# A change to a kernel

A Trainium2 kernel in Tile. Each change is traced through the code before it is run; then its result is given, and at the end why.

## The inputs

From the reference program:

~~~python
kernel_name = 'mk_flamingo_gated_d1_seqx_r2_6b4097'
~~~

The reference program's inputs, by name, type and shape:

~~~text
x: float32 [16, 224, 512]
ctx_768: float32 [16, 750, 384]
mask_BxS2_bk0: bool [16, 750]
g_xattn: float32 [1]
g_ffn: float32 [1]
L0_xattn_W_q: float32 [512, 512]
L0_xattn_W_k: float32 [384, 512]
L0_xattn_W_v: float32 [384, 512]
L0_xattn_W_o: float32 [512, 512]
L0_xattn_b_o: float32 [512]
L0_ffn_w1: float32 [2048, 512]
L0_ffn_b1: float32 [2048]
L0_ffn_w2: float32 [512, 2048]
L0_ffn_b2: float32 [512]
~~~

## The kernel

This version passes the check below. Parts that the changes do not touch are left out, as marked.

~~~python
from contextlib import ExitStack
import concourse.bass as bass
import concourse.tile as tile
from concourse import mybir
from concourse.masks import make_identity
from concourse._compat import with_exitstack
F32 = mybir.dt.float32
BF16 = mybir.dt.bfloat16
AF = mybir.ActivationFunctionType
ALU = mybir.AluOpType
AX = mybir.AxisListType
HEADS = 8
DH = 64
EPS = 1e-5
FMAX = 3.4028234663852886e38
RND = 12582912.0
GROUP = 4
CAPS = (192,) * 8 + (128,) * 8
F8 = mybir.dt.float8e4
def order_batches(ctx, tc, sh, mask, x, context):
    nc = tc.nc
    P = 128
    B, J = mask.shape
    S = x.shape[1]
    NJ = 6
    TJ = J // NJ
    const = sh.const
    sel = ctx.enter_context(tc.tile_pool(name="sel", bufs=1))
    ps = ctx.enter_context(tc.tile_pool(name="ps_sel", bufs=1, space=bass.MemoryType.PSUM))
    m8 = sel.tile([B, J], mask.dtype, name="m8")
    nc.sync.dma_start(m8, mask)
    m = sel.tile([B, J], BF16, name="m")
    def numbers(tile, pattern, base, step):
        nc.gpsimd.iota(
            tile, pattern=pattern, base=base, channel_multiplier=step, allow_small_or_imprecise_dtypes=True
        )
    number = sel.tile([B, 1], F32, name="number")
    numbers(number, [[0, 1]], 0, 1)
    across = sel.tile([B, B], F32, name="across")
    numbers(across, [[1, B]], 0, 0)
    number_of = sel.tile([B, P], F32, name="number_of")
    numbers(number_of, [[0, P]], 0, 1)
    spread_no = sel.tile([P, 4, 8], F32, name="spread_no")
    start = sel.tile([P, B], F32, name="start")
    numbers(start, [[-S, B]], 0, 0)
    at = sel.tile([P, 4, 8], F32, name="at_token")
    numbers(at, [[7 * P, 4], [P, 8]], 0, 1)
    def spread(dst, src, first, second):
        by4 = src.rearrange("p (g s) -> p g s", s=4)
        first.tensor_copy(
            dst.rearrange("p g (s two) -> p g s two", two=2), by4.unsqueeze(3).to_broadcast([P, 4, 4, 2])
        )
        first.tensor_copy(dst[96:128, :, 1:2], by4[96:128, :, 1:2])
        first.tensor_copy(dst[64:128, :, 3:4], by4[64:128, :, 2:3])
        second.tensor_copy(dst[32:64, :, 5:6], by4[32:64, :, 3:4])
        second.tensor_copy(dst[64:128, :, 5:6], by4[64:128, :, 3:4])
    spread(spread_no, start, nc.gpsimd, nc.gpsimd)
    nc.gpsimd.tensor_tensor(at, at, spread_no, ALU.add)
    tri = sel.tile([TJ, TJ], BF16, name="tri")
# ... lines 60 to 63 left out
    sh.one = one = const.tile([TJ, TJ], BF16, name="one")
    nc.gpsimd.memset(one, 1.0)
    cap = sel.tile([1, B], F32, name="cap")
    nc.gpsimd.memset(cap[:, :8], CAPS[0] + 0.5)
    nc.gpsimd.memset(cap[:, 8:], CAPS[8] + 0.5)
    kept = sel.tile([B, 1], F32, name="kept_of")
    nc.vector.tensor_reduce(kept, m8, AX.X, ALU.add)
    nc.gpsimd.tensor_copy(m, m8)
    key = sel.tile([B, 1], F32, name="key")
    nc.vector.scalar_tensor_tensor(key, kept, float(B), number, ALU.mult, ALU.add)
    diag = sel.tile([B, B], F32, name="diag")
    nc.vector.tensor_scalar(diag, sh.ident[:B, :B], key, None, ALU.mult)
    pk = ps.tile([B, B], F32, name="pk")
    nc.tensor.matmul(pk, lhsT=sh.ones[:B, :B], rhs=diag, start=True, stop=True)
    above = sel.tile([B, B], F32, name="above")
    nc.vector.tensor_scalar(above, pk, key, None, ALU.is_gt)
    rank = sel.tile([B, 1], F32, name="rank")
    nc.vector.tensor_reduce(rank, above, AX.X, ALU.add)
    perm = sel.tile([B, B], F32, name="perm")
    nc.vector.tensor_scalar(perm, across, rank, None, ALU.is_equal)
    kept_bc = sel.tile([B, P], F32, name="kept_bc")
    nc.vector.tensor_scalar(kept_bc, sh.ones[:B, :], kept, None, ALU.mult)
    perm16 = sel.tile([B, B], BF16, name="perm16")
    nc.gpsimd.tensor_copy(perm16, perm)
    po = ps.tile([P, 2, B], F32, name="po")
    nc.tensor.matmul(po[:, 0, :], lhsT=kept_bc, rhs=perm, start=True, stop=True)
    nc.tensor.matmul(po[:, 1, :], lhsT=number_of, rhs=perm, start=True, stop=True)
    pm = ps.tile([P, NJ, B], F32, name="pm")
    for n in range(NJ):
        nc.tensor.matmul(pm[:TJ, n, :], lhsT=m[:, n * TJ : (n + 1) * TJ], rhs=perm16, start=True, stop=True)
    mT = sel.tile([TJ, NJ, B], BF16, name="mT")
    nc.scalar.copy(mT, pm[:TJ])
    pc = ps.tile([P, NJ, B], F32, name="pc")
    nc.tensor.matmul(pc[:TJ], lhsT=tri, rhs=mT, start=True, stop=False)
    for k in range(1, NJ):
        nc.tensor.matmul(pc[:TJ, k:, :], lhsT=one, rhs=mT[:, : NJ - k, :], start=False, stop=(k == NJ - 1))
    sh.upto = const.tile([TJ, NJ, B], F32, name="upto")
    nc.scalar.copy(sh.upto, pc[:TJ])
    sh.slots = const.tile([P, 2, B], F32, name="slots")
    nc.vector.tensor_copy(sh.slots, po)
    odd = sel.tile([1, 2, B], F32, name="odd")
    nc.vector.tensor_tensor(odd[:, 0, :], sh.slots[0:1, 0, :], cap, ALU.is_gt)
    nc.vector.tensor_scalar(odd[:, 1, :], sh.slots[0:1, 0, :], 0.5, None, ALU.is_lt)
    odds = sel.tile([1, 1], F32, name="odds")
    nc.vector.tensor_reduce(odds, odd, AX.XY, ALU.add)
    n_odd = const.tile([1, 1], mybir.dt.int32, name="n_odd")
    nc.vector.tensor_copy(n_odd, odds)
    where = sel.tile([P, 4, 8], F32, name="where")
    spread(where, sh.slots[:, 1, :], nc.vector, nc.gpsimd)
    sh.token = const.tile([P, 4, 8], mybir.dt.int32, name="token")
# ... lines 114 to 121 left out
    sh.n_odd = nc.values_load(n_odd[0:1, 0:1], min_val=0, max_val=2 * B)
# ... lines 123 to 125 left out
def flamingo_gated_kernel(
# ... lines 127 to 135 left out
    w_v: bass.AP,
    w_o: bass.AP,
    b_o: bass.AP,
    w1: bass.AP,
# ... lines 140 to 143 left out
):
    nc = tc.nc
    P = 128
    D = x.shape[2]
    C = context.shape[2]
    FF = w1.shape[0]
    ND, NC, NF = D // P, C // P, FF // P
    sh = Shared()
    sh.FF, sh.D = FF, D
    sh.const = const = ctx.enter_context(tc.tile_pool(name="const", bufs=1))
    sh.w1_dram, sh.w2_dram = w1, w2
    sh.ident = const.tile([P, P], F32, name="ident")
    sh.ident16 = const.tile([P, P], BF16, name="ident16")
    sh.ones = const.tile([P, P], F32, name="ones")
    sh.mhalf = const.tile([P, 2], F32, name="mhalf")
    sh.wk = const.tile([P, NC, D], F32, name="wk_sb")
    sh.wv = const.tile([P, NC, D], F32, name="wv_sb")
    sh.wq = const.tile([P, ND, D], F32, name="wq_sb")
    sh.wo = const.tile([P, ND, D], F32, name="wo_sb")
    sh.w1T = const.tile([P, ND, FF], F8, name="w1T")
    sh.w2T = const.tile([P, NF, D], F8, name="w2T")
    sh.bo = const.tile([P, D], F32, name="bo_bc")
    sh.b1 = const.tile([P, FF], F32, name="b1_bc")
    sh.b2 = const.tile([P, D], F32, name="b2_bc")
    sh.tgates = const.tile([P, 2], F32, name="tgates")
    gates = const.tile([P, 2], F32, name="gates")
    nc.gpsimd.memset(sh.ones, 1.0)
    make_identity(nc, sh.ident)
    with ExitStack() as stage:
        order_batches(stage, tc, sh, mask, x, context)
    nc.vector.tensor_copy(sh.ident16, sh.ident)
    nc.gpsimd.memset(sh.mhalf, -0.5)
    nc.sync.dma_start(sh.wq, w_q.rearrange("(c p) i -> p c i", p=P))
    nc.sync.dma_start(sh.wk, w_k.rearrange("(c p) i -> p c i", p=P))
    nc.sync.dma_start(sh.wv, w_v.rearrange("(c p) i -> p c i", p=P))
    nc.sync.dma_start(gates[:, 0:1], g_xattn.partition_broadcast(P))
    nc.sync.dma_start(gates[:, 1:2], g_ffn.partition_broadcast(P))
    nc.scalar.activation(sh.tgates, gates, AF.Tanh)
    def late_loads():
        nc.sync.dma_start(sh.bo, b_o.partition_broadcast(P))
        nc.sync.dma_start(sh.b2, b2.partition_broadcast(P))
        nc.sync.dma_start(sh.wo, w_o.rearrange("(c p) i -> p c i", p=P))
        nc.sync.dma_start(sh.b1, b1.partition_broadcast(P))
    with tc.If(sh.n_odd == 0) as few:
        with ExitStack() as stage:
            compact_path(stage, tc, sh, x, context, out, late_loads)
    with few.Else():
        with ExitStack() as stage:
            late_loads()
            dense_path(stage, tc, sh, x, context, mask, out)
def ternary_weights(tc, sh, gen, evict):
    nc = tc.nc
    P = 128
    FF, D = sh.FF, sh.D
    w1, w2, w1T, w2T, ones, ident16, const = sh.w1_dram, sh.w2_dram, sh.w1T, sh.w2T, sh.ones, sh.ident16, sh.const
    inv_sw = []
    with tc.tile_pool(name="prep", bufs=2) as prep:
        NPC = 4
        W = FF * D // P // NPC
        for wi, wsrc in enumerate((w1, w2)):
            raws = []
            sums = const.tile([P, NPC], F32, name=f"wsums_{wi}")
            for k in range(NPC):
                raw = prep.tile([P, W], F32, tag="raw", name=f"raw_{wi}_{k}", bufs=6)
                rows = wsrc.shape[0] // NPC
                nc.sync.dma_start(
                    raw.rearrange("p (a d) -> p a d", d=wsrc.shape[1]),
                    wsrc[k * rows : (k + 1) * rows, :].rearrange("(a p) d -> p a d", p=P),
                )
                nc.vector.tensor_reduce(
                    sums[:, k : k + 1], raw, AX.X, ALU.add, apply_absolute_value=True
                )
                raws.append(raw)
            tot = const.tile([P, 1], F32, name=f"wtot_{wi}")
            nc.vector.tensor_reduce(tot, sums, AX.X, ALU.add)
            pt = gen([P, 1], F32, f"wtotp_{wi}")
            nc.tensor.matmul(pt, lhsT=ones, rhs=tot, start=True, stop=True)
            mean = const.tile([P, 1], F32, name=f"wmean_{wi}")
            nc.vector.tensor_scalar(mean, pt, 1.0 / (FF * D), 1e-5, ALU.mult, ALU.max)
            sw = const.tile([P, 1], F32, name=f"sw_{wi}")
            nc.vector.reciprocal(sw, mean)
            isw = const.tile([P, 1], F32, name=f"isw_{wi}")
            nc.vector.reciprocal(isw, sw)
            inv_sw.append(isw)
            for k in range(NPC):
                raw = raws[k]
                nc.vector.tensor_scalar(raw, raw, sw, -1.0, ALU.mult, ALU.max)
                nc.vector.tensor_scalar(raw, raw, 1.0, RND, ALU.min, ALU.add)
                wq16 = prep.tile([P, W], BF16, tag="wq16", name=f"wq16_{wi}_{k}")
                nc.scalar.activation(wq16, raw, AF.Copy, bias=-RND)
                if wi == 0:
                    for half in range(2):
                        pt = gen([P, 2, 4, P], BF16, f"w1p_{k}_{half}")
                        for dd in range(2):
                            for a in range(4):
                                at = a * D + (2 * half + dd) * P
                                nc.tensor.transpose(pt[:, dd, a, :], wq16[:, at : at + P], ident16)
                        evict(
                            w1T[:, 2 * half : 2 * half + 2, k * 4 * P : (k + 1) * 4 * P],
                            pt.rearrange("p d a f -> p d (a f)"),
                        )
                else:
                    for half in range(2):
                        pt = gen([P, 8, P], BF16, f"w2p_{k}_{half}")
                        for f in range(8):
                            at = (8 * half + f) * P
                            nc.tensor.transpose(pt[:, f, :], wq16[:, at : at + P], ident16)
                        evict(w2T[:, 8 * half : 8 * half + 8, k * P : (k + 1) * P], pt)
    return inv_sw
def dense_path(ctx, tc, sh, x, context, mask, out):
    nc = tc.nc
    P = 128
    B, S, D = x.shape
    _, J, C = context.shape
    FF = sh.FF
    NQ = 2
    TQ = S // NQ
    NJ = 6
    TJ = J // NJ
    JH = J // 2
    ND = D // P
    NC = C // P
    NF = FF // P
    NP = HEADS // 2
    NB = 512
    ident, ident16, mhalf = sh.ident, sh.ident16, sh.mhalf
    wk_sb, wv_sb, wq_sb, wo_sb, w1T, w2T = sh.wk, sh.wv, sh.wq, sh.wo, sh.w1T, sh.w2T
    bo_bc, b1_bc, b2_bc, tgates = sh.bo, sh.b1, sh.b2, sh.tgates
    bo_bc, b1_bc, b2_bc, tgates = bo_bc[:TQ], b1_bc[:TQ], b2_bc[:TQ], tgates[:TQ]
    pa = ctx.enter_context(tc.tile_pool(name="pa", bufs=1))
    ps_sim = ctx.enter_context(tc.tile_pool(name="ps_sim", bufs=2, space=bass.MemoryType.PSUM))
    ps_gen = ctx.enter_context(tc.tile_pool(name="ps_gen", bufs=3, space=bass.MemoryType.PSUM))
    ps_av = ctx.enter_context(tc.tile_pool(name="ps_av", bufs=1, space=bass.MemoryType.PSUM))
    turn = [0]
    def evict(dst, src):
        turn[0] += 1
        kind = {"saturate": False} if dst.dtype == F8 else {}
        if turn[0] % 2:
            nc.vector.tensor_copy(dst, src, **kind)
        else:
            nc.scalar.copy(dst, src, **kind)
    def gen(shape, dtype, name):
        return ps_gen.tile(shape, dtype, tag="gen", name=name)
    def load_context(b):
        ctx_sb = pa.tile([TJ, NJ, C], F32, tag="ctx", name=f"ctx_{b}")
        nc.sync.dma_start(ctx_sb, context[b].rearrange("(n p) c -> p n c", p=TJ))
        return ctx_sb
    ctx0 = load_context(0)
    live = {}
    def steps_context(b, ctx_sb=None):
        st = live.setdefault(b, {})
        def load():
            st["ctx"] = ctx_sb if ctx_sb is not None else load_context(b)
            st["ctxT"] = pa.tile([P, NC, J], F32, tag="ctxT", name=f"ctxT_{b}")
            st["kT"] = pa.tile([P, NP, J], F32, tag="kv", name=f"kT_{b}", bufs=3)
        def trans(c, h):
            pt = gen([P, JH], F32, f"ctxp_{b}_{c}_{h}")
            for n in range(3):
                nc.tensor.transpose(
                    pt[:, n * TJ : (n + 1) * TJ],
                    st["ctx"][:, 3 * h + n, c * P : (c + 1) * P],
                    ident[:TJ, :TJ],
                )
            evict(st["ctxT"][:, c, h * JH : (h + 1) * JH], pt)
        def keys(p, h):
            pk = gen([P, JH], F32, f"kp_{b}_{p}_{h}")
            for c in range(NC):
                nc.tensor.matmul(
                    pk,
                    lhsT=wk_sb[:, c, p * P : (p + 1) * P],
                    rhs=st["ctxT"][:, c, h * JH : (h + 1) * JH],
                    start=(c == 0),
                    stop=(c == NC - 1),
                )
            evict(st["kT"][:, p, h * JH : (h + 1) * JH], pk)
        steps = [load]
        steps += [lambda c=c, h=h: trans(c, h) for h in range(2) for c in range(NC)]
        steps += [lambda p=p, h=h: keys(p, h) for p in range(NP) for h in range(2)]
        return steps
    def values(b):
        st = live[b]
        v_sb = pa.tile([TJ, NJ, D], F32, tag="kv", name=f"v_{b}", bufs=3)
        for n in range(NJ):
            pv = gen([TJ, D], F32, f"vp_{b}_{n}")
            for c in range(NC):
                nc.tensor.matmul(
                    pv,
                    lhsT=st["ctxT"][:, c, n * TJ : (n + 1) * TJ],
                    rhs=wv_sb[:, c, :],
                    start=(c == 0),
                    stop=(c == NC - 1),
                )
            evict(v_sb[:, n, :], pv)
        st["v"] = v_sb
    for step in steps_context(0, ctx0):
        step()
    values(0)
    inv_sw = ternary_weights(tc, sh, gen, evict)
    pb = ctx.enter_context(tc.tile_pool(name="pb", bufs=1))
    def small(name, n=1):
        return pb.tile([TQ, n], F32, tag=f"s{n}", name=name, bufs=24 if n == 1 else 4)
    def rsqrt_into(dst, src, scale):
        nc.gpsimd.tensor_scalar(dst, src, scale, EPS, ALU.mult, ALU.add)
        nc.gpsimd.tensor_tensor(dst, dst, mhalf[:TQ, 0:1], ALU.pow)
    def layernorm(dst, src, name):
        stats = small(f"bs_{name}", 6)
        nc.vector.bn_stats(stats, src)
        mv = small(f"mv_{name}", 2)
        nc.vector.bn_aggr(mv, stats)
        rstd = small(f"rs_{name}")
        rsqrt_into(rstd, mv[:, 1:2], 1.0)
        nc.vector.tensor_scalar(dst, src, mv[:, 0:1], rstd, ALU.subtract, ALU.mult)
    def row(name):
        return pb.tile([TQ, D], F32, tag="row", name=name, bufs=4)
    def steps_query(b):
        st = live.setdefault(b, {})
        def load():
            st["y"] = []
            for q in range(NQ):
                y = pb.tile([TQ, D], F32, tag="y", name=f"y_{b}_{q}", bufs=2 * GROUP + 2)
                nc.sync.dma_start(y, x[b, q * TQ : (q + 1) * TQ, :])
                st["y"].append(y)
            mb = pb.tile([TQ, J], F32, tag="mask", name=f"mask_{b}", bufs=2)
            nc.gpsimd.dma_start(mb, mask[b].partition_broadcast(TQ))
            nc.gpsimd.tensor_scalar(mb, mb, -1.0, FMAX, ALU.add, ALU.mult)
            st["mask"] = mb
            st["qT"] = pb.tile([P, NP, S], F32, tag="qT", name=f"qT_{b}", bufs=2)
            st["xn"] = []
        def norm(q):
            xn = row(f"xn_{b}_{q}")
            layernorm(xn, st["y"][q], f"x_{b}_{q}")
            st["xn"].append(xn)
        def trans(q):
            if q == 0:
                st["xnT"] = pb.tile([P, ND, S], F32, tag="xnT", name=f"xnT_{b}", bufs=1)
            pt = gen([P, ND, TQ], F32, f"xnp_{b}_{q}")
            for d in range(ND):
                nc.tensor.transpose(
                    pt[:, d, :], st["xn"][q][:, d * P : (d + 1) * P], ident[:TQ, :TQ]
                )
            evict(st["xnT"][:, :, q * TQ : (q + 1) * TQ], pt)
        def query(p):
            pq = gen([P, S], F32, f"qp_{b}_{p}")
            for d in range(ND):
                nc.tensor.matmul(
                    pq,
                    lhsT=wq_sb[:, d, p * P : (p + 1) * P],
                    rhs=st["xnT"][:, d, :],
                    start=(d == 0),
                    stop=(d == ND - 1),
                )
            nc.scalar.mul(st["qT"][:, p, :], pq, DH**-0.5)
        steps = [load]
        steps += [lambda q=q: norm(q) for q in range(NQ)]
        steps += [lambda q=q: trans(q) for q in range(NQ)]
        steps += [lambda p=p: query(p) for p in range(NP)]
        return steps
    def scores(b, q, p):
        st = live[b]
        sims = [
            ps_sim.tile([TQ, 2, NB], F32, tag="sim", name=f"sim_{b}_{q}_{p}_{j}") for j in range(2)
        ]
        for h in range(2):
            for j in range(2):
                nc.tensor.matmul(
                    sims[j][:, h, :JH],
                    lhsT=st["qT"][j * DH : (j + 1) * DH, p, q * TQ : (q + 1) * TQ],
                    rhs=st["kT"][j * DH : (j + 1) * DH, p, h * JH : (h + 1) * JH],
                    start=True,
                    stop=True,
                )
        if p == 0:
            st["sum", q] = pb.tile([TQ, HEADS], F32, tag="sum", name=f"sum_{b}_{q}", bufs=3)
        probs = []
        for j in range(2):
            pr = pb.tile([TQ, J], F32, tag="p", name=f"p_{b}_{q}_{p}_{j}", bufs=4)
            nmax = small(f"nm_{b}_{q}_{p}_{j}")
            nc.vector.tensor_tensor_reduce(
                out=pr.rearrange("t (h k) -> t h k", h=2),
                in0=sims[j][:, :, :JH],
                in1=st["mask"].rearrange("t (h k) -> t h k", h=2),
                scale=-1.0,
                scalar=FMAX,
                op0=ALU.add,
                op1=ALU.min,
                accum_out=nmax,
            )
            h = 2 * p + j
            nc.scalar.activation(
                pr, pr, AF.Exp, bias=nmax, scale=-1.0, accum_out=st["sum", q][:, h : h + 1]
            )
            probs.append(pr)
        return probs
    def weighted(b, q, p, probs):
        st = live[b]
        pT = []
        for g in range(3):
# ... lines 441 to 446 left out
            t = pb.tile([TJ, 4, TQ], F32, tag="pT", name=f"pT_{b}_{q}_{p}_{g}", bufs=4)
            evict(t, pt)
            pT.append(t)
        if p == 0:
            st["av", q] = ps_av.tile([TQ, D], F32, tag="av", name=f"av_{b}_{q}")
# ... lines 452 to 462 left out
        if p == NP - 1:
            rec = pb.tile([TQ, HEADS], F32, tag="sum", name=f"rec_{b}_{q}", bufs=3)
# ... lines 465 to 473 left out
    def project(b, q):
        st = live[b]
# ... lines 476 to 480 left out
        xoT = pb.tile([P, ND, TQ], F32, tag="pT", name=f"xoT_{b}_{q}", bufs=4)
# ... lines 482 to 506 left out
    def ffn_norm(b, q):
        nm = f"{b}_{q}"
        f = {}
        xn = row(f"fx_{nm}")
        layernorm(xn, live[b]["y"][q], f"f_{nm}")
        xq = pb.tile([TQ, D], BF16, tag="xq", name=f"xq_{nm}", bufs=2)
        r, sa, f["c1"] = quant_scales(xn, small(f"ss1_{nm}"), xq, D, inv_sw[0], f"1_{nm}")
        nc.vector.tensor_scalar(xn, xn, r, sa, ALU.mult, ALU.mult)
        nc.vector.tensor_scalar(xq, xn, RND, -RND, ALU.add, ALU.add)
        f["xq"] = xq
        return f
    def ffn_up(b, q, f):
# ... lines 519 to 522 left out
        xqT = pb.tile([P, ND, TQ], BF16, tag="xqT", name=f"xqT_{nm}", bufs=2)
        evict(xqT, pt)
        h = pa.tile([TQ, FF], F32, tag="kv", name=f"h_{nm}", bufs=3)
        for g in range(FF // (2 * NB)):
            ph = ps_sim.tile([TQ, 2, NB], F32, tag="sim", name=f"hp_{nm}_{g}")
            for i in range(2):
                at = (2 * g + i) * NB
                for d in range(ND):
# ... lines 531 to 536 left out
                    )
            cols = slice(2 * g * NB, 2 * (g + 1) * NB)
            nc.vector.scalar_tensor_tensor(
                h[:, cols], ph.rearrange("t i n -> t (i n)"), f["c1"], b1_bc[:, cols], ALU.mult, ALU.add
            )
        nc.scalar.activation(h, h, AF.Gelu)
        hq = pb.tile([TQ, FF], BF16, tag="hq", name=f"hq_{nm}", bufs=2)
# ... lines 544 to 548 left out
    def ffn_down(b, q, f):
        nm = f"{b}_{q}"
        hqT = pb.tile([P, NF, TQ], BF16, tag="hqT", name=f"hqT_{nm}", bufs=1)
        for g in range(NF // 8):
            pt = gen([P, 8, TQ], BF16, f"hqp_{nm}_{g}")
            for i in range(8):
                at = (8 * g + i) * P
                nc.tensor.transpose(pt[:, i, :], f["hq"][:, at : at + P], ident16[:TQ, :TQ])
            evict(hqT[:, 8 * g : 8 * g + 8, :], pt)
        po = gen([TQ, D], F32, f"fp_{nm}")
        for k in range(NF):
# ... lines 560 to 564 left out
        nc.vector.scalar_tensor_tensor(o, o, tgates[:, 1:2], live[b]["y"][q], ALU.mult, ALU.add)
        nc.sync.dma_start(out[b, q * TQ : (q + 1) * TQ, :], o)
    for step in steps_query(0):
        step()
    NU = NQ * NP
    for g0 in range(0, B, GROUP):
        batches = range(g0, g0 + GROUP)
        units = [(b, q, p) for b in batches for q in range(NQ) for p in range(NP)]
        probs = scores(*units[0])
        todo = []
        late = []
        for i, (b, q, p) in enumerate(units):
            if q == 0 and p == 0:
                if "v" not in live[b]:
                    values(b)
                todo = steps_context(b + 1) + steps_query(b + 1) if b + 1 < B else []
            u = q * NP + p
            n = -(-len(todo) // (NU - u))
            for step in todo[:n]:
                step()
            todo = todo[n:]
            after = scores(*units[i + 1]) if i + 1 < len(units) else None
            while late:
                project(*late.pop())
            weighted(b, q, p, probs)
            if p == NP - 1:
                late.append((b, q))
            probs = after
        while late:
            project(*late.pop())
        tiles = [(b, q) for b in batches for q in range(NQ)]
# ... lines 596 to 605 left out
def compact_path(ctx, tc, sh, x, context, out, late_loads):
    nc = tc.nc
    P = 128
    B, S, D = x.shape
    _, J, C = context.shape
    FF = sh.FF
    NQ = 2
    TQ = S // NQ
    NJ = 6
    TJ = J // NJ
    ND = D // P
    NC = C // P
    NF = FF // P
    NP = HEADS // 2
    NB = 512
    NTOK = B * S // P
    RING = 4 * S
# ... lines 623 to 626 left out
    pa = ctx.enter_context(tc.tile_pool(name="pa", bufs=1))
    ps_sim = ctx.enter_context(tc.tile_pool(name="ps_sim", bufs=2, space=bass.MemoryType.PSUM))
    ps_gen = ctx.enter_context(tc.tile_pool(name="ps_gen", bufs=4, space=bass.MemoryType.PSUM))
    load = {"v": 0.0, "s": 0.0}
    def evict(dst, src, cols):
        kind = {"saturate": False} if dst.dtype == F8 else {}
        v, s = 80 + 1.2 * cols, 90 + 1.0 * cols
        if load["v"] + v <= load["s"] + s:
            load["v"] += v
            nc.vector.tensor_copy(dst, src, **kind)
        else:
            load["s"] += s
            nc.scalar.copy(dst, src, **kind)
    def gen(shape, dtype, name):
        return ps_gen.tile(shape, dtype, tag="gen", name=name)
    def wide(shape, dtype, name):
        return ps_sim.tile(shape, dtype, tag="sim", name=name)
    def numbers(tile, pattern, base, step):
        nc.gpsimd.iota(
            tile, pattern=pattern, base=base, channel_multiplier=step, allow_small_or_imprecise_dtypes=True
        )
    def pow_half(dst):
        nc.gpsimd.tensor_tensor(dst, dst, sh.mhalf[:, : dst.shape[1]], ALU.pow)
    def small(name, n=2):
        return pa.tile([P, n], F32, tag=f"s{n}", name=name, bufs=24 if n == 2 else 6)
    def token(t):
        return sh.token[:, t // 7, t % 7 : t % 7 + 1]
    x_rows = x.rearrange("b s d -> (b s) d")
    out_rows = out.rearrange("b s d -> (b s) d")
    def fetch_x(dst, t):
        nc.gpsimd.indirect_dma_start(
            out=dst,
            out_offset=None,
            in_=x_rows,
            in_offset=bass.IndirectOffsetOnAxis(ap=token(t), axis=0),
            bounds_check=B * S - 1,
            oob_is_err=False,
        )
    place = pa.tile([P, 256], BF16, name="place")
    numbers(place[:, :192], [[1, 192]], 0, 0)
    numbers(place[:, 192:], [[1, 64]], 128, 0)
    place_f = pa.tile([TQ, 320], BF16, name="place_f")
    numbers(place_f[:, :192], [[1, 192]], 0, 0)
    numbers(place_f[:, 192:], [[1, P]], 0, 0)
    first = pa.tile([P, B], F32, name="first")
# ... lines 672 to 674 left out
    def select(s):
        st = live[s]
        nt = 2 if CAPS[s] > P else 1
        ind = pa.tile([TJ, NJ, 256], BF16, tag="ind", name=f"ind_{s}", bufs=1)
        for n in range(NJ):
# ... lines 680 to 693 left out
        keys = pa.tile([P, 2], I32, tag="keys", name=f"keys_{s}", bufs=3)
        nc.vector.tensor_scalar(
            keys[:, :nt], pi[:, :nt], float(J - 1), first[:, s : s + 1], ALU.min, ALU.add
        )
        st["keys"] = keys
        mb = pa.tile([TQ, 320], F32, tag="mask", name=f"mask_{s}", bufs=1)
        nm = 320 if nt > 1 else P
        nc.vector.tensor_scalar(
            mb[:, :nm], place_f[:, :nm], sh.slots[:TQ, 0, s : s + 1], -FMAX, ALU.is_ge, ALU.mult
        )
        st["mask"] = mb
    def gather(s):
        st = live[s]
        nt = 2 if CAPS[s] > P else 1
        kept = pa.tile([P, 2, C], F32, tag="ctx", name=f"ctx_{s}", bufs=2)
        for t in range(nt):
            nc.gpsimd.indirect_dma_start(
                out=kept[:, t, :],
                out_offset=None,
                in_=kctx,
                in_offset=bass.IndirectOffsetOnAxis(ap=st["keys"][:, t : t + 1], axis=0),
                bounds_check=B * J - 1,
                oob_is_err=False,
            )
        st["ctx"] = kept
    v_rest = []
    for i in range(2):
        t = pa.tile([P, NP, 2, DH], F32, name=f"v_rest_{i}")
        nc.gpsimd.memset(t, 0.0)
        v_rest.append(t)
    def context_pieces(s):
        st = live[s]
        cap = CAPS[s]
        nt = 2 if cap > P else 1
        def trans(c0, c1):
            if c0 == 0:
                st["ctxT"] = pa.tile([P, NC, 256], F32, tag="ctxT", name=f"ctxT_{s}", bufs=1)
                st["kT"] = pa.tile([P, NP, 320], F32, tag="kT", name=f"kT_{s}", bufs=2)
                st["v"] = pa.tile([P, D], F32, tag="v", name=f"v_{s}", bufs=2)
            pt = gen([P, c1 - c0, nt * P], F32, f"ctxp_{s}_{c0}")
            for c in range(c0, c1):
                for t in range(nt):
                    nc.tensor.transpose(
                        pt[:, c - c0, t * P : (t + 1) * P], st["ctx"][:, t, c * P : (c + 1) * P], ident
                    )
            evict(st["ctxT"][:, c0:c1, : nt * P], pt, (c1 - c0) * nt * P)
        def keys(p0):
            pk = gen([P, 2, cap], F32, f"kp_{s}_{p0}")
            for p in (p0, p0 + 1):
                for c in range(NC):
                    nc.tensor.matmul(
                        pk[:, p - p0, :],
                        lhsT=sh.wk[:, c, p * P : (p + 1) * P],
                        rhs=st["ctxT"][:, c, :cap],
                        start=(c == 0),
                        stop=(c == NC - 1),
                    )
            evict(st["kT"][:, p0 : p0 + 2, :cap], pk, 2 * cap)
            if cap > P:
                evict(st["kT"][DH:, p0 : p0 + 2, 192:], pk[DH:, :, :P], 2 * P)
        def values(t):
            pv = gen([P, D], F32, f"vp_{s}_{t}")
            for c in range(NC):
                nc.tensor.matmul(
                    pv,
                    lhsT=st["ctxT"][:, c, t * P : (t + 1) * P],
                    rhs=sh.wv[:, c, :],
                    start=(c == 0),
                    stop=(c == NC - 1),
                )
            if t == 0:
                evict(st["v"], pv, D)
            else:
                st["v_rest"] = v_rest[s % 2]
                by = pv.rearrange("p (i j d) -> p i j d", j=2, d=DH)
                for j in range(2):
                    rows = slice(j * DH, (j + 1) * DH)
                    evict(st["v_rest"][rows, :, j, :], by[rows, :, j, :], D // 2)
        pieces = [(0.5 * nt, lambda: trans(0, 2)), (0.3 * nt, lambda: trans(2, 3))]
        pieces += [(0.01 * cap, lambda p=p: keys(p)) for p in (0, 2)]
        pieces += [(2.6, lambda t=t: values(t)) for t in range(nt)]
        return pieces
    normed = {}
    def fetch(i):
        xp = pa.tile([P, 2, D], F32, tag="x", name=f"x_{i}", bufs=3)
        for k in range(2):
            fetch_x(xp[:, k, :], 2 * i + k)
        normed[i] = xp
    def norm(i, ks=(0, 1)):
        xp = normed[i]
        name = f"x{i}_{ks[0]}"
        part = slice(ks[0], ks[-1] + 1)
        mv = small(f"mv_{name}", 4).rearrange("p (k n) -> p k n", k=2)
        for k in ks:
            st = small(f"bs_{name}_{k}", 6)
            nc.vector.bn_stats(st, xp[:, k, :])
# ... lines 790 to 800 left out
    def slot_xnT(s):
        if "xnT" not in live[s]:
            live[s]["xnT"] = pa.tile([P, ND, S], F32, tag="xnT", name=f"xnT_{s}", bufs=2)
        return live[s]["xnT"]
    def turn(t):
# ... lines 806 to 809 left out
        while a < (t + 1) * P:
            s = a // S
            b = min((t + 1) * P, (s + 1) * S)
            evict(
                slot_xnT(s)[:, :, a - s * S : b - s * S],
                pt[:, :, a - t * P : b - t * P],
# ... lines 816 to 818 left out
    def query_pieces(s):
        st = live[s]
        def query(p):
            if p == 0:
                st["qT"] = pa.tile([P, NP, S], F32, tag="qT", name=f"qT_{s}", bufs=2)
            pq = gen([P, 2, S], F32, f"qp_{s}_{p}")
            for i in range(2):
                for d in range(ND):
# ... lines 827 to 832 left out
                    )
            evict(st["qT"][:, p : p + 2, :], pq, 2 * S)
        pieces = [(0.4, lambda t=t: turn(t)) for t in tiles_of(s)]
        pieces += [(3.0, lambda p=p: query(p)) for p in (0, 2)]
        return pieces
    def tiles_of(s):
        return range(-(-s * S // P), -(-(s + 1) * S // P))
    def norm_pieces(s):
        pieces = []
        for t in tiles_of(s):
            if t % 2 == 0:
                pieces.append((0.0, lambda t=t: norm(t // 2)))
                if t // 2 + 2 < NTOK // 2:
                    pieces.append((0.0, lambda t=t: fetch(t // 2 + 2)))
        return pieces
    UNITS = [(q, u) for u in range(2) for q in range(NQ)]
    def scores(s, n):
        st = live[s]
        cap = CAPS[s]
        q, u = UNITS[n]
        sim = wide([TQ, 2, 2, 256], F32, f"sim_{s}_{n}")
        begin = P if cap > P else 0
        for i in range(2):
            p = 2 * u + i
            for j in range(2):
                nc.tensor.matmul(
                    sim[:, j, i, :cap],
                    lhsT=st["qT"][j * DH : (j + 1) * DH, p, q * TQ : (q + 1) * TQ],
                    rhs=st["kT"][j * DH : (j + 1) * DH, p, j * begin : j * begin + cap],
                    start=True,
                    stop=True,
                )
        probs = pa.tile([TQ, 4, 192], F32, tag="p", name=f"p_{s}_{n}", bufs=3)
        total = small(f"sum_{s}_{n}", 4)
        for i in range(2):
            for j in range(2):
                h = 2 * i + j
                nmax = pa.tile([TQ, 1], F32, tag="nm", name=f"nm_{s}_{n}_{h}", bufs=12)
                nc.vector.tensor_tensor_reduce(
                    out=probs[:, h, :cap],
                    in0=sim[:, j, i, :cap],
                    in1=st["mask"][:, j * begin : j * begin + cap],
                    scale=-(DH**-0.5),
                    scalar=FMAX,
                    op0=ALU.add,
                    op1=ALU.min,
                    accum_out=nmax,
                )
                nc.scalar.activation(
                    probs[:, h, :cap],
                    probs[:, h, :cap],
                    AF.Exp,
                    bias=nmax,
                    scale=-1.0,
                    accum_out=total[:TQ, h : h + 1],
                )
        rec = small(f"rec_{s}_{n}", 4)
        nc.vector.reciprocal(rec[:TQ], total[:TQ])
        nc.gpsimd.tensor_tensor(
            probs[:, :, :cap],
            probs[:, :, :cap],
            rec[:TQ].unsqueeze(2).to_broadcast([TQ, 4, cap]),
            ALU.mult,
        )
        load["v"] += 4 * (150 + 1.05 * cap + 83) + 150
        load["s"] += 4 * (250 + 0.96 * cap + 187)
        st["p", n] = probs
    def turn_probs(s, n):
        st = live[s]
        q, u = UNITS[n]
        cols = slice(q * TQ, (q + 1) * TQ)
        probs = st.pop(("p", n))
        if n == 0:
            st["pT"] = pa.tile([P, 12, S], F32, tag="pT", name=f"pT_{s}", bufs=1)
        pt = gen([P, 4, TQ], F32, f"ptp_{s}_{n}")
        for h in range(4):
            c = CAPS[s] - P if h % 2 else 0
            nc.tensor.transpose(pt[:, h, :], probs[:, h, c : c + P], ident[:TQ, :TQ])
        evict(st["pT"][:, 4 * u : 4 * u + 4, cols], pt, 4 * TQ)
        if CAPS[s] > P:
            pt = gen([P, 2, TQ], F32, f"ptr_{s}_{n}")
            for i in range(2):
                c = 2 * i * 192 + P
                nc.tensor.transpose(
                    pt[:, i, :], probs.rearrange("t h k -> t (h k)")[:, c : c + P], ident[:TQ, :TQ]
                )
            evict(st["pT"][:, 8 + 2 * u : 10 + 2 * u, cols], pt, 2 * TQ)
    xoT = pa.tile([P, NP, RING], F32, name="xoT")
    def weighted(s):
        st = live[s]
        rest = CAPS[s] > P
        av = wide([P, 2, NB], F32, f"av_{s}")
        by = av[:, :, : 2 * S].rearrange("p a (i q) -> p a i q", i=2)
        for a in range(2):
            for i in range(2):
                p = 2 * a + i
                for j in range(2):
                    nc.tensor.matmul(
                        by[j * DH : (j + 1) * DH, a, i, :],
                        lhsT=st["v"][:, (2 * p + j) * DH : (2 * p + j + 1) * DH],
                        rhs=st["pT"][:, 2 * p + j, :],
                        start=(i == 0),
                        stop=(not rest and i == 1),
                    )
        if rest:
            for a in range(2):
                for i in range(2):
                    p = 2 * a + i
                    nc.tensor.matmul(
                        by[:, a, i, :],
                        lhsT=st["v_rest"][:, p].rearrange("p j d -> p (j d)"),
                        rhs=st["pT"][:, 8 + p, :],
                        start=False,
                        stop=(i == 1),
                    )
        at = (s % 4) * S
        for a in range(2):
            evict(xoT[:, 2 * a : 2 * a + 2, at : at + S], by[:, a], 2 * S)
    def attention_pieces(s):
        a = 4.0 if CAPS[s] > P else 2.6
        t = 0.8 if CAPS[s] > P else 0.5
        c = 1.4 if CAPS[s] > P else 1.0
        def both(n):
            scores(s, n)
            scores(s, n + 1)
        def wait():
            pass
        pieces = [(3.0, wait)]
        pieces += [(t, lambda n=n: turn_probs(s, n)) for n in (0, 1)]
        pieces += [(c, lambda: both(2)), (3.0, wait)]
        pieces += [(t, lambda n=n: turn_probs(s, n)) for n in (2, 3)]
        pieces += [(1.0, wait), (a, lambda: weighted(s))]
        return pieces
    pairs = {}
    late = {}
    def residual(i):
        f = pairs[i] = {}
        f["y"] = y = late["rows"].tile([P, 2, D], F32, tag="y", name=f"y_{i}", bufs=3)
        for k in range(2):
            fetch_x(y[:, k, :], 2 * i + k)
        for k in range(2):
            nc.gpsimd.tensor_tensor(y[:, k, :], y[:, k, :], sh.bo, ALU.add)
    def project(i, k):
        y = pairs[i]["y"]
        at = (2 * i + k) * P % RING
        po = gen([P, D], F32, f"op_{i}_{k}")
        for d in range(ND):
            nc.tensor.matmul(
                po, lhsT=xoT[:, d, at : at + P], rhs=sh.wo[:, d, :], start=(d == 0), stop=(d == ND - 1)
            )
        nc.vector.scalar_tensor_tensor(y[:, k, :], po, sh.tgates[:, 0:1], y[:, k, :], ALU.mult, ALU.add)
        load["v"] += 700
    def quantiser(amax, part, least, name):
        k = small(f"k_{name}")
        nc.vector.tensor_scalar(k[:, part], amax[:, part], least, 1.0 / 127.0, ALU.max, ALU.mult)
        nc.vector.reciprocal(k[:, part], k[:, part])
        load["v"] += 300
        return k
    def unquantiser(amax, r, part, isw, name):
        c = small(f"c_{name}")
        nc.gpsimd.tensor_tensor(c[:, part], amax[:, part], r[:, part], ALU.mult)
        nc.gpsimd.tensor_scalar(c[:, part], c[:, part], 1e-5, None, ALU.max)
        nc.gpsimd.tensor_scalar(c[:, part], c[:, part], isw, None, ALU.mult)
        return c
    def normalise(i, ks=(0, 1)):
        f = pairs[i]
        y = f["y"]
        name = f"{i}_{ks[0]}"
        part = slice(ks[0], ks[-1] + 1)
        mv = small(f"mv_y{name}", 4).rearrange("p (k n) -> p k n", k=2)
        if ks[0] == 0:
            f["fx"] = late["rows"].tile([P, 2, D], F32, tag="hq", name=f"fx_{i}", bufs=3)
            f["xq"] = pa.tile([P, 2, D], BF16, tag="xq", name=f"xq_{i}", bufs=2)
            f["xqT"] = pa.tile([P, 2 * ND, P], BF16, tag="xq", name=f"xqT_{i}", bufs=2)
# ... lines 1007 to 1012 left out
        amax = small(f"a1_{name}")
        nc.vector.tensor_reduce(amax[:, part], fx[:, part, :], AX.X, ALU.max, apply_absolute_value=True)
        scale = quantiser(amax, part, 1e-5 * EPS, f"1_{name}")
        for k in ks:
            nc.vector.tensor_scalar(xq.bitcast(I16)[:, k, :], fx[:, k, :], scale[:, k : k + 1], None, ALU.mult)
        nc.vector.tensor_copy(xq[:, part, :], xq.bitcast(I16)[:, part, :])
        nc.sync.dma_start_transpose(
            out=xqT[:, ks[0] * ND : (ks[-1] + 1) * ND, :], in_=xq[:, part, :].rearrange("p n d -> p (n d)")
        )
# ... lines 1022 to 1029 left out
    def up(i, k, g):
        f = pairs[i]
        if g == 0:
            f["h", k] = pa.tile([P, FF], F32, tag="h", name=f"h_{i}_{k}", bufs=2)
        h = f["h", k]
        ph = wide([P, 2, NB], F32, f"hp_{i}_{k}_{g}")
        for n in range(2):
            at = (2 * g + n) * NB
            for d in range(ND):
# ... lines 1039 to 1044 left out
                )
        cols = slice(2 * g * NB, 2 * (g + 1) * NB)
        nc.vector.scalar_tensor_tensor(
            h[:, cols], ph.rearrange("t i n -> t (i n)"), f["c1", k], sh.b1[:, cols], ALU.mult, ALU.add
        )
        load["v"] += 1280
    def gelu(i, ks=(0, 1)):
        f = pairs[i]
        name = f"{i}_{ks[0]}"
        part = slice(ks[0], ks[-1] + 1)
        ss = small(f"ss_{name}")
        amax = small(f"a2_{name}")
        for k in ks:
            nc.scalar.activation(f["h", k], f["h", k], AF.Gelu)
        for k in ks:
            h = f["h", k]
            nc.vector.tensor_reduce(amax[:, k : k + 1], h, AX.X, ALU.max, apply_absolute_value=True)
            scale = quantiser(amax, slice(k, k + 1), 1e-5 * EPS**0.5, f"2_{i}_{k}")
            hq = late["rows"].tile([P, FF], BF16, tag="hq", name=f"hq_{i}_{k}", bufs=3)
            nc.vector.tensor_scalar(hq.bitcast(I16), h, scale[:, k : k + 1], None, ALU.mult)
            nc.vector.tensor_copy(hq, hq.bitcast(I16))
            f["hqT", k] = hqT = late["rows"].tile([P, NF, P], BF16, tag="hqT", name=f"hqT_{i}_{k}", bufs=2)
            nc.sync.dma_start_transpose(out=hqT, in_=hq)
        for k in ks:
            sq = late["rows"].tile([P, FF], BF16, tag="hq", name=f"sq_{i}_{k}", bufs=3)
# ... lines 1070 to 1078 left out
    def down(i, k):
# ... lines 1080 to 1088 left out
        nc.gpsimd.indirect_dma_start(
# ... lines 1090 to 1093 left out
            bounds_check=B * S - 1,
            oob_is_err=False,
        )
    NPAIR = NTOK // 2
    def up_pieces(i):
        p = [(1.8, lambda k=k, g=g: up(i, k, g)) for k in range(2) for g in range(2)]
        return p + [(0.0, lambda: gelu(i))]
    def down_pieces(i):
        return [(3.5, lambda k=k: down(i, k)) for k in range(2)]
    def project_pieces(i):
        p = [(3.5, lambda k=k: project(i, k)) for k in range(2)]
        return p + [(0.0, lambda: normalise(i))]
    W = 1024
    NPC = FF * D // P // W
    sh.isw = [None, None]
    raws = {}
    weight_sums = []
    def load_weights(wi, c):
        raws[wi, c] = raw = late["raw"].tile([P, W], F32, tag="raw", name=f"raw_{wi}_{c}", bufs=NPC)
        if wi == 0 and c == 0:
            nc.scalar.copy(raw[0:1, 0:1], live[0]["ctx"][0:1, 0, 0:1])
        if wi == 0:
            nc.sync.dma_start(
                raw.rearrange("p (a d) -> p a d", d=D),
                sh.w1_dram[c * 2 * P : (c + 1) * 2 * P, :].rearrange("(a p) d -> p a d", p=P),
            )
        else:
            at = c % 2 * W
            nc.sync.dma_start(raw, sh.w2_dram[c // 2 * P : (c // 2 + 1) * P, at : at + W])
    def sum_weights(wi, c):
        if c == 0:
            weight_sums.append(pa.tile([P, NPC], F32, name=f"wsums_{wi}"))
        if c == 1:
            late["junk"] = pa.tile([P, FF], F32, tag="h", name=f"junk_{wi}", bufs=2)
        raw = raws[wi, c]
        if c % 2 == 0:
            nc.vector.tensor_reduce(
                weight_sums[wi][:, c : c + 1], raw, AX.X, ALU.add, apply_absolute_value=True
            )
        else:
            nc.scalar.activation(late["junk"][:, :W], raw, AF.Abs, accum_out=weight_sums[wi][:, c : c + 1])
    weight_scale = [None, None]
    def scale_weights(wi):
        tot = small(f"wtot_{wi}")
        nc.vector.tensor_reduce(tot[:, 0:1], weight_sums[wi], AX.X, ALU.add)
        pt = gen([P, 1], F32, f"wtotp_{wi}")
        nc.tensor.matmul(pt, lhsT=sh.ones, rhs=tot[:, 0:1], start=True, stop=True)
        mean = small(f"wmean_{wi}")
        nc.vector.tensor_scalar(mean[:, 0:1], pt, 1.0 / (FF * D), 1e-5, ALU.mult, ALU.max)
        sw = pa.tile([P, 1], F32, name=f"sw_{wi}")
        nc.vector.reciprocal(sw, mean[:, 0:1])
        isw = pa.tile([P, 1], F32, name=f"isw_{wi}")
        nc.vector.reciprocal(isw, sw)
        if wi == 0:
            nc.vector.tensor_scalar(isw, isw, 1.0 / 127.0, None, ALU.mult)
        else:
            nc.vector.tensor_scalar(isw, isw, sh.tgates[:, 1:2], 1.0 / 127.0, ALU.mult, ALU.mult)
        weight_scale[wi] = sw
        sh.isw[wi] = isw
    quantised = {}
    def round_weights(wi, c):
        raw = raws.pop((wi, c))
        quantised[wi, c] = w16 = pa.tile([P, W], BF16, tag="xq", name=f"w16_{wi}_{c}", bufs=2)
        nc.vector.tensor_scalar(raw, raw, weight_scale[wi], 1.0, ALU.mult, ALU.min)
        nc.vector.tensor_scalar(w16.bitcast(I16), raw, -1.0, None, ALU.max)
        nc.vector.tensor_copy(w16, w16.bitcast(I16))
        load["v"] += 1700
    def turn_weights(wi, c):
        w16 = quantised.pop((wi, c))
        pt = gen([P, 8, P], BF16, f"wp_{wi}_{c}")
        if wi == 0:
            for d in range(ND):
                for a in range(2):
                    at = a * D + d * P
                    nc.tensor.transpose(pt[:, 2 * d + a, :], w16[:, at : at + P], ident16)
            evict(w1T[:, :, c * 2 * P : (c + 1) * 2 * P], pt.rearrange("p (d a) f -> p d (a f)", d=ND), 8 * P)
        else:
            for f in range(8):
                nc.tensor.transpose(pt[:, f, :], w16[:, f * P : (f + 1) * P], ident16)
            f = c % 2 * 8
            evict(w2T[:, f : f + 8, c // 2 * P : (c // 2 + 1) * P], pt, 8 * P)
    def weight_pieces(wi):
        p = []
        if wi == 1:
            p += [(0.0, lambda c=c: load_weights(wi, c)) for c in range(NPC)]
        p += [(0.4, lambda c=c: sum_weights(wi, c)) for c in range(NPC)]
        p += [(0.1, lambda: scale_weights(wi))]
        for c in range(NPC + 1):
            if c < NPC:
                p += [(0.0, lambda c=c: round_weights(wi, c))]
            if c > 0:
                p += [(0.6, lambda c=c: turn_weights(wi, c - 1))]
        return p
    def merge(*streams):
# ... lines 1188 to 1190 left out
        pos = [0] * len(streams)
        while True:
            left = [n for n in range(len(streams)) if pos[n] < len(streams[n])]
            if not left:
# ... lines 1195 to 1200 left out
    def weave(a, b):
        outl = []
        ia = ib = 0
        while ia < len(a) or ib < len(b):
            if ib >= len(b) or (ia < len(a) and ia * len(b) <= ib * len(a)):
                outl.append(a[ia])
                ia += 1
            else:
                outl.append(b[ib])
                ib += 1
        return outl
    fetch(0)
    select(0)
    gather(0)
    norm(0, (0,))
    norm(0, (1,))
    fetch(1)
    select(1)
    gather(1)
    for piece in query_pieces(0) + context_pieces(0):
        piece[1]()
    fetch(2)
    for _, piece in norm_pieces(1):
        piece()
    select(2)
    late["stage"] = ExitStack()
    late["raw"] = late["stage"].enter_context(tc.tile_pool(name="raw", bufs=1))
    for c in range(NPC):
        load_weights(0, c)
    late_loads()
    scores(0, 0)
    scores(0, 1)
    begun = 0
    for s in range(B):
        other = norm_pieces(s + 2) if s + 2 < B else []
        if s + 2 < B:
            other.append((0.0, lambda s=s: gather(s + 2)))
        if s + 3 < B:
            other.append((0.0, lambda s=s: select(s + 3)))
        if s + 1 < B:
            other += weave(context_pieces(s + 1), query_pieces(s + 1))
        flow = []
        if s < 2:
            flow = weight_pieces(s)
        elif 256 * (begun + 1) <= S * s:
            if begun == 0:
                nc.gpsimd.tensor_scalar(sh.bo, sh.bo, sh.tgates[:, 0:1], None, ALU.mult)
                nc.gpsimd.tensor_scalar(sh.b2, sh.b2, sh.tgates[:, 1:2], None, ALU.mult)
            i = begun
            begun += 1
            flow.append((0.0, lambda i=i: residual(i)))
            flow += project_pieces(i)
            if i >= 2:
# ... lines 1254 to 1257 left out
        if s == 1:
            late["stage"].close()
            late["rows"] = ctx.enter_context(tc.tile_pool(name="rows", bufs=1))
# ... lines 1261 to 1263 left out
    while begun < NPAIR + 2:
# ... lines 1265 to 1267 left out
        if i < NPAIR:
            a.append((0.0, lambda i=i: residual(i)))
            a += project_pieces(i)
        b = down_pieces(i - 2) if i - 2 < NPAIR else []
        c = up_pieces(i - 1) if i - 1 < NPAIR else []
        for _, piece in a + weave(c, b):
            piece()
_INS = [
# ... lines 1276 to 1279 left out
_OUTS = [((16, 224, 512), "float32")]
def kernel(**inputs):
# ... lines 1282 to 1285 left out
    from concourse.bass_utils import run_bass_kernel_spmd as _run
    nc = _bacc.Bacc("TRN2", target_bir_lowering=False, num_devices=1)
    arrays, args = {}, []
    for name in _INS:
        a = _np.ascontiguousarray(inputs[name])
        arrays[f"in_{name}_dram"] = a
        args.append(nc.dram_tensor(f"in_{name}_dram", a.shape, _mybir.dt.from_np(a.dtype), kind="ExternalInput").ap())
    for i, (shape, dtype) in enumerate(_OUTS):
        dt = _mybir.dt.from_np(_np.dtype(dtype))
        args.append(nc.dram_tensor(f"out_{i}_dram", shape, dt, kind="ExternalOutput").ap())
# ... lines 1296 to 1301 left out
~~~

## The check

Each version is built for the chip and then run in the instruction-level simulator with its race detector on. The run must end, and the outputs must be finite and agree with the reference within bounds. A version can fail by a data race, a semaphore race, a deadlock, NaN or inf, wrong values, a read of memory that it has not written, or a refusal by the build. The simulator fills memory that was never written with NaN and refuses most reads of bytes that still belong to an earlier tile. Tile gives a tile its slot at its first write; tiles of one tag take their slots in the order in which the code first writes them, while other ready work may be reordered; a deadlock over slots is found when the kernel is built. The race detector takes semaphore waits and drains, with what follows from them, as order. Queue order serves between TensorE's matmuls and transposes, except in the row-tile case below; on another engine it does not order a compute instruction's write after an earlier compute instruction's read, whatever the distance. It also counts as data races, when nothing orders them, two engines on one PSUM bank and 32-partition quadrant, reads included; two matmuls from different row tiles of one tiling mode into one bank and quadrant; and two Pool instructions in which different Q7 cores both read or both write the same 16 partitions, the cores being counted from each operand's start partition. A wait on an engine's compute instruction covers its earlier compute instructions. Most reads of SBUF or PSUM bytes last written under another tensor's name are refused, padding included.

## Change 1, to the kernel above

~~~diff
--- before.py
+++ after.py
@@ -179,17 +179,24 @@
     nc.sync.dma_start(gates[:, 0:1], g_xattn.partition_broadcast(P))
     nc.sync.dma_start(gates[:, 1:2], g_ffn.partition_broadcast(P))
     nc.scalar.activation(sh.tgates, gates, AF.Tanh)
-    def late_loads():
+    def late_loads(crossed):
         nc.sync.dma_start(sh.bo, b_o.partition_broadcast(P))
         nc.sync.dma_start(sh.b2, b2.partition_broadcast(P))
-        nc.sync.dma_start(sh.wo, w_o.rearrange("(c p) i -> p c i", p=P))
+        by = w_o.rearrange("(c p) i -> p c i", p=P)
+        if crossed:
+            h = P // 2
+            nc.sync.dma_start(sh.wo[:, 0::2, :], by[:, 0::2, :])
+            nc.sync.dma_start(sh.wo[:h, 1::2, :], by[h:, 1::2, :])
+            nc.sync.dma_start(sh.wo[h:, 1::2, :], by[:h, 1::2, :])
+        else:
+            nc.sync.dma_start(sh.wo, by)
         nc.sync.dma_start(sh.b1, b1.partition_broadcast(P))
     with tc.If(sh.n_odd == 0) as few:
         with ExitStack() as stage:
             compact_path(stage, tc, sh, x, context, out, late_loads)
     with few.Else():
         with ExitStack() as stage:
-            late_loads()
+            late_loads(False)
             dense_path(stage, tc, sh, x, context, mask, out)
 def ternary_weights(tc, sh, gen, evict):
     nc = tc.nc
@@ -716,11 +723,6 @@
                 oob_is_err=False,
             )
         st["ctx"] = kept
-    v_rest = []
-    for i in range(2):
-        t = pa.tile([P, NP, 2, DH], F32, name=f"v_rest_{i}")
-        nc.gpsimd.memset(t, 0.0)
-        v_rest.append(t)
     def context_pieces(s):
         st = live[s]
         cap = CAPS[s]
@@ -764,11 +766,11 @@
             if t == 0:
                 evict(st["v"], pv, D)
             else:
-                st["v_rest"] = v_rest[s % 2]
+                st["v_rest"] = pa.tile([P, NP, DH], F32, tag="v_rest", name=f"v_rest_{s}", bufs=2)
                 by = pv.rearrange("p (i j d) -> p i j d", j=2, d=DH)
                 for j in range(2):
                     rows = slice(j * DH, (j + 1) * DH)
-                    evict(st["v_rest"][rows, :, j, :], by[rows, :, j, :], D // 2)
+                    evict(st["v_rest"][rows], by[rows, :, j, :], D // 2)
         pieces = [(0.5 * nt, lambda: trans(0, 2)), (0.3 * nt, lambda: trans(2, 3))]
         pieces += [(0.01 * cap, lambda p=p: keys(p)) for p in (0, 2)]
         pieces += [(2.6, lambda t=t: values(t)) for t in range(nt)]
@@ -927,8 +929,9 @@
             for i in range(2):
                 p = 2 * a + i
                 for j in range(2):
+                    rows = slice((i ^ j) * DH, ((i ^ j) + 1) * DH)
                     nc.tensor.matmul(
-                        by[j * DH : (j + 1) * DH, a, i, :],
+                        by[rows, a, i, :],
                         lhsT=st["v"][:, (2 * p + j) * DH : (2 * p + j + 1) * DH],
                         rhs=st["pT"][:, 2 * p + j, :],
                         start=(i == 0),
@@ -938,13 +941,16 @@
             for a in range(2):
                 for i in range(2):
                     p = 2 * a + i
-                    nc.tensor.matmul(
-                        by[:, a, i, :],
-                        lhsT=st["v_rest"][:, p].rearrange("p j d -> p (j d)"),
-                        rhs=st["pT"][:, 8 + p, :],
-                        start=False,
-                        stop=(i == 1),
-                    )
+                    for j in range(2):
+                        keys = slice(j * DH, (j + 1) * DH)
+                        rows = slice((i ^ j) * DH, ((i ^ j) + 1) * DH)
+                        nc.tensor.matmul(
+                            by[rows, a, i, :],
+                            lhsT=st["v_rest"][keys, p, :],
+                            rhs=st["pT"][keys, 8 + p, :],
+                            start=False,
+                            stop=(i == 1),
+                        )
         at = (s % 4) * S
         for a in range(2):
             evict(xoT[:, 2 * a : 2 * a + 2, at : at + S], by[:, a], 2 * S)
@@ -1227,7 +1233,7 @@
     late["raw"] = late["stage"].enter_context(tc.tile_pool(name="raw", bufs=1))
     for c in range(NPC):
         load_weights(0, c)
-    late_loads()
+    late_loads(True)
     scores(0, 0)
     scores(0, 1)
     begun = 0
~~~

### Trace

1. The hunks in order.
- `late_loads(crossed)`: `sh.wo` is loaded by three DMAs when crossed, with the partition halves swapped for odd chunks; the dense path passes False.
- The two zeroed `v_rest_{i}` tiles and their Pool memsets are removed.
- `values(1)`: `v_rest` becomes a tagged tile `[P, NP, DH]`, `bufs=2`, written by two evictions of 64 partitions.
- `weighted`, first loop: the output partitions of `by` become `(i ^ j) * DH`.
- `weighted`, `rest` loop: one K=128 matmul becomes two K=64 matmuls per `(a, i)` into `av` (tag `sim`).
- The compact path calls `late_loads(True)`.

2. Shapes. `_OUTS` gives B=16, S=224, D=512, so TQ=112, ND=4, NP=4. `av = wide([P, 2, NB], F32)` holds 512 fp32 per `a`, 2 KiB, so `a` selects one bank. `by` uses columns 0:448; i=0 is 0:224 and i=1 is 224:448 of the same bank. `CAPS[s] > P` holds for s=0..7, so `rest` is true from the first slot.

3. The `wo` loads. `0::2` covers chunks 0 and 2 on all partitions. For chunks 1 and 3, partitions 0:64 receive source rows `[h:]` and partitions 64:128 receive `[:h]`. The three destinations are disjoint and cover the tile. The SBUF side takes partitions from dim 0; the chunk step of 1024 elements stays inside the row of 2048. Runs are 2 KiB, dtype unchanged, so the sync queue is legal. `project` reads `sh.wo[:, d, :]`, and Tile makes that read wait on the writers.

4. Does the crossing match `xoT`? Chunk `p = 2a + i` is odd exactly when i=1. For i=1, j=0 goes to rows 64:128 (head 2p) and j=1 to rows 0:64 (head 2p+1). The eviction `xoT[:, 2*a : 2*a+2, ...]` keeps partitions. So partitions 0:64 of chunk 1 hold head 3, features 192:256, and `sh.wo[:h, 1]` holds `w_o` rows 128+64..255 = 192:256. The contraction pairs correctly; chunk 3 gives head 7 against rows 448:512.

5. `v_rest` writes. For j=0, rows 0:64 take `by[0:64, :, 0, :]`, shape [64, 4, 64]; for j=1, rows 64:128 take `by[64:128, :, 1, :]`. Every byte of the tile is written under its name before `weighted` reads it, so the removed memsets leave no hole. The old zero blocks only cancelled cross terms of the K=128 product, and the K=64 matmuls omit those terms. The two evictions may fall on different engines, but they read quadrants 0-1 and 2-3 of the `pv` bank. SBUF use falls from 2×2 KiB to 2×1 KiB. The memsets carried no wait that another tile needed.

6. Slots of tag `v_rest`. `v_rest_0` is written in the prologue, `v_rest_{s+1}` in trip s, and `weighted(s)` reads `v_rest_s` in trip s. At s=0 tiles 0 and 1 are live; at s=1 tile 2 needs the slot that `weighted(0)` frees; at s=6 tile 7 takes the slot of tile 5. The freeing reader stands a whole trip earlier in the code, so two slots suffice and the build finds no cycle. `merge` is partly left out, and this count does not depend on the order inside a trip.

7. Values of the split. `pT[:, 8+p]` is the transpose of flat columns `2*i*192 + 128` onward: 64 columns of the even head (keys 128:192), then the first 64 columns of the odd head. `keys` j=0 therefore pairs the even head's probabilities with `v_rest[0:64, p]`, and j=1 the odd head's with `v_rest[64:128, p]`, the same blocks as before. The output rows equal those of the first loop for the same head.

8. Written-bits, first loop, bank a. (i0,j0) starts on partitions 0:64 and clears quadrants 0-1; (i0,j1) starts on 64:128 and clears quadrants 2-3. (i1,j0) writes 64:128, columns 224:448, `start=False`, bits clear, overwrite; (i1,j1) does the same on 0:64. No later start touches the bank, so the `rest` matmuls add onto set bits. All first-loop matmuls have K=128 from partition 0, a single row tile, for which queue order serves.

9. The `rest` matmuls for a=0, in issue order, as (row tile from `keys`, output partitions, columns):
- M1 (i0,j0): row 0, partitions 0:64, columns 0:224.
- M2 (i0,j1): row 64, partitions 64:128, columns 0:224.
- M3 (i1,j0): row 0, partitions 64:128, columns 224:448.
- M4 (i1,j1): row 64, partitions 0:64, columns 224:448.
All four are K=64, M=64, one tiling mode. Both operands start at the same partition, 0 or 64, which is a legal tile position. M1/M2 and M3/M4 differ in row tile and also in quadrant, so those pairs do not meet.

10. Do different row tiles meet in one bank and quadrant across i? M2 (row 64) and M3 (row 0) both write quadrants 2-3 of bank a=0, back to back. M1 (row 0) and M4 (row 64) both write quadrants 0-1. The columns are disjoint, but the Trainium skill, page "PSUM — Partial Sum Buffer", states that different row tiles must not access one bank together, that software has to synchronise them, and that such writes into one bank and quadrant raised the collision error. Its page "TensorE: Matmul & The Clock Gate" states that matmuls on distinct row groups run concurrently, starting a few nanoseconds apart, so in-order start and end do not keep M2 and M3 apart.

11. Is there a wait between M2 and M3? Tile gives two TensorE instructions on one bank queue order only, and the check refuses that across row tiles of one tiling mode in one quadrant. M3 reads `v_rest[0:64, 1]` and `pT[0:64, 9]`; any wait it carries is on an eviction by VectorE or ScalarE. Those evictions were needed before M1 or precede `weighted`, and none depends on M2, since the first reader of `av` is the eviction after all eight matmuls. Nothing orders M3 after M2. The same pairs recur for a=1 and for s=1..7. In `scores` the row tile j selects `sim[:, j]`, its own bank, which separates those K=64 matmuls; the new loop has both j in bank a.

12. Is the path reached? `n_odd` depends on the drawn mask, which is not printed. The caps of 192 and 128 against a mask-driven count, and the name `few`, point to the compact path as the normal one. On the dense path the change reduces to the old single `wo` load.

13. Weighing. Build rules, slot counts, first writes, written-bits and values all close in steps 3 to 8. The remaining fault is structural and holds on every schedule: M2 and M3 in `weighted(0)`, different row tiles of the 64×64 mode, write quadrants 2-3 of one `av` bank with queue order alone. The residual doubt is a dense-path run or an unseen refusal of the matmul operands. The forecast is a data race by PSUM bank conflict at the first `rest` loop.

Verdict before the run: it fails with a data race (chance of passing: 12 in 100).

### Result

The version failed with a data race.

~~~text
PsumBankConflict: PSUM bank conflict (core 0): PE WRITE(av_0_812) and the earlier PE WRITE(av_0_812) both use PSUM bank 0, partitions 64-95, and nothing orders them: the earlier instruction is PE instruction #351 and engine PE is only synchronized with PE instructions through #303. PSUM collision: two Tensor Engine matmuls from different row tiles (stationary operands at SBUF partitions 64 and 0, tiling mode 64x64) write the same PSUM bank quadrant (partitions 64-127 and 64-127) without ordering. The PE array runs different row tiles of one tiling mode concurrently; on trn2 this is NRT error 1004 (PSUM_COLLISION) at 4 or more fp32 columns per matmul and silently wrong sums at 1-2 columns.
Prior Instruction I-822 :  PE Matmult out=[dt.float32@av_0_812_set+65536:[[1024, 64], [1, 224]]] in=[dt.float32@pT_0_603_set+173824:[[2688, 64], [1, 224]], dt.float32@v_rest_0_384_set+16384:[[256, 64], [1, 64]]] start_tensor_calc=False stop_tensor_calc=False tile_size=(64, 64) tile_position=(64, 64) 
Current Instruction I-823 :  PE Matmult out=[dt.float32@av_0_812_set+65760:[[1024, 64], [1, 224]]] in=[dt.float32@pT_0_603_set+2016:[[2688, 64], [1, 224]], dt.float32@v_rest_0_384_set+64:[[256, 64], [1, 64]]] start_tensor_calc=False stop_tensor_calc=True tile_size=(64, 64) tile_position=(0, 64) 
~~~

## Trying a fix

Step 10 found it: I-822 is M2 (stationary operand at partition 64), I-823 is M3 (partition 0). Both write `av_0_812`, bank 0, partitions 64-127, and PE is synchronized only through #303, before #351. Selecting the bank by `i` separates them and keeps the crossing.

~~~diff
--- before.py
+++ after.py
@@ -925,5 +925,5 @@
         rest = CAPS[s] > P
         av = wide([P, 2, NB], F32, f"av_{s}")
-        by = av[:, :, : 2 * S].rearrange("p a (i q) -> p a i q", i=2)
+        by = av[:, :, : 2 * S].rearrange("p i (a q) -> p i a q", a=2)
         for a in range(2):
             for i in range(2):
@@ -932,9 +932,9 @@
                     rows = slice((i ^ j) * DH, ((i ^ j) + 1) * DH)
                     nc.tensor.matmul(
-                        by[rows, a, i, :],
+                        by[rows, i, a, :],
                         lhsT=st["v"][:, (2 * p + j) * DH : (2 * p + j + 1) * DH],
                         rhs=st["pT"][:, 2 * p + j, :],
-                        start=(i == 0),
-                        stop=(not rest and i == 1),
+                        start=(a == 0),
+                        stop=(not rest and a == 1),
                     )
         if rest:
@@ -946,13 +946,13 @@
                         rows = slice((i ^ j) * DH, ((i ^ j) + 1) * DH)
                         nc.tensor.matmul(
-                            by[rows, a, i, :],
+                            by[rows, i, a, :],
                             lhsT=st["v_rest"][keys, p, :],
                             rhs=st["pT"][keys, 8 + p, :],
                             start=False,
-                            stop=(i == 1),
+                            stop=(a == 1),
                         )
         at = (s % 4) * S
-        for a in range(2):
-            evict(xoT[:, 2 * a : 2 * a + 2, at : at + S], by[:, a], 2 * S)
+        for i in range(2):
+            evict(xoT[:, i::2, at : at + S], by[:, i], 2 * S)
     def attention_pieces(s):
         a = 4.0 if CAPS[s] > P else 2.6
~~~

Bank i=0 takes row tile 0 on partitions 0:64 and 64 on 64:128; bank i=1 takes them the other way round, so no bank and quadrant sees both. Starts move to a=0, once per bank and half, so a=1 overwrites on clear bits. Each eviction reads one bank into chunks i and i+2, with `xoT` contents unchanged. The strided eviction and a fault hidden behind the race are small remaining risks. No space is added. Chance of passing: 90 in 100.

The patched version passed the check.

The run confirms that banks chosen by `i` clear the race and that the moved starts, flags and strided `xoT` evictions keep the values; the hunks were not tested singly, and the patched version was not run on a chip. It cures the fault and keeps the whole crossing. In the failing version one bank was finished after the a=0 half of the `rest` loop, whereas now both need a=1. No other printed place needs mending.

## Why change 1 failed

The rule that decides is in the message and in the Trainium skill, page "PSUM — Partial Sum Buffer": matmuls from different row tiles of one tiling mode must not write one bank and quadrant unordered. Before the change one K=128 matmul over the zero-padded `v_rest` kept every `rest` write in a single row tile.

A chip would be harmed: 224 columns exceeds the 4 at which the page reports error 1004. The vendor guide quoted there forbids the whole bank, the message only the quadrant; the repair still shares each bank across row tiles, in different quadrants.

The trace in hindsight. Steps 9 to 11 decided it: the pair they single out is the reported one, and "Nothing orders M3 after M2" holds.

Step 11's remark "both j in bank a" is true but is not by itself the cause: the patched version still has both j in one bank, and what mattered was the shared quadrant. The second pair, M1 and M4, is not reported, and the patched version puts its two matmuls in different banks.

Step 12 guessed the path from the caps and the name `few`; the tensor names in the message show that the compact path ran. The build accepted the K=64 operands and the two `v_rest` slots, which settles step 13's doubt about a refusal and step 6, where `merge` was partly left out. The failing version's values in steps 4, 7 and 8 were never compared; the patched version's, with the same crossing and the same split of keys, were and agreed.

To carry over. When a matmul is split into matmuls of smaller K on different partitions, list for each its operand start partition, its PSUM bank and its output quadrants. Any bank and quadrant reached from two row tiles of one tiling mode needs a wait, an explicit drain or another layout, even when the columns are disjoint.
